# A change to a kernel

A Trainium2 kernel in raw Bass. Each change is traced through the code before it is run; then its result is given, and at the end why.

## The inputs

From the reference program:

~~~python
kernel_name = 'mk_gnn_ffn_d1_gnn_r8_44c12b'
~~~

The reference program's inputs, by name, type and shape:

~~~text
x: float32 [6250, 256]
src: int32 [106250]
dst: int32 [106250]
edge_type_400: int32 [106250]
L0_gnn_rel1: float32 [400, 256]
L0_gnn_W_in1: float32 [256, 256]
L0_gnn_W_out1: float32 [256, 256]
L0_gnn_W_loop1: float32 [256, 256]
L0_gnn_b1: float32 [256]
L0_gnn_rel2: float32 [400, 256]
L0_gnn_W_in2: float32 [256, 256]
L0_gnn_W_out2: float32 [256, 256]
L0_gnn_W_loop2: float32 [256, 256]
L0_gnn_b2: float32 [256]
L0_gnn_res: float32 [1]
L0_gnn_mu_w: float32 [256, 256]
L0_gnn_mu_b: float32 [256]
L0_ffn_Wr: float32 [256, 8]
L0_ffn_br: float32 [8]
L0_ffn_W1: float32 [8, 256, 512]
L0_ffn_b1: float32 [8, 512]
L0_ffn_W2: float32 [8, 512, 256]
L0_ffn_b2: float32 [8, 256]
L0_ffn_gamma: float32 [256]
L0_ffn_beta: float32 [256]
~~~

## The kernel

This version passes the check below. Parts that the changes do not touch are left out, as marked.

~~~python
from contextlib import ExitStack
import concourse.bass as bass
from concourse import mybir
ALU = mybir.AluOpType
ACT = mybir.ActivationFunctionType
F32 = mybir.dt.float32
I32 = mybir.dt.int32
U32 = mybir.dt.uint32
F32R = mybir.dt.float32r
AX_X = mybir.AxisListType.X
ds = bass.ds
P = 128
NODES, DIM = 6250, 256
DC = DIM // P
CHUNK = 2 * P
CHUNKS = -(-NODES // CHUNK)
NODES_PAD = CHUNKS * CHUNK
EDGES = 106250
HALF = EDGES // 2
GROUP = 4
RING = 16
GROUPS_IN_RING = RING // GROUP
TILES_HALF = -(-HALF // (P * RING)) * RING
TILES = 2 * TILES_HALF
GROUPS = TILES // GROUP
STEPS = TILES // RING
WIN = 64
HOT_ACT = 2
WINDOWS = -(-NODES // WIN)
ACC_W = NODES_PAD
assert NODES - 1 + WIN <= ACC_W
FAR = 16384
RELS = 400
FULL = RELS // P
REST = RELS - FULL * P
RCHUNKS = FULL + 1
assert 0 < REST and 2 * REST <= P
HID = 512
HC = HID // P
EXPERTS = 8
TOP = 2
EPS = 1e-5
BUFS = 4
CAPACITY = float(-(-NODES * 5 // (4 * EXPERTS)))
def wait_past(eng, sem, value):
    if not isinstance(value, int) or value > 0:
        eng.wait_ge(sem, value)
def wait_apart(eng, sem, value, passed):
    if not isinstance(value, int) or value > 0:
        eng.wait_ge(sem, value)
        eng.sem_inc(passed, 1)
def over_chunks(eng, *stages, ring=2):
    def turn(c, step, q):
        for lag, stage in stages:
            if not isinstance(c, int) or 0 <= c - lag < CHUNKS:
                stage(c - lag, (q - lag) % ring, step + (q - lag) // ring)
    last = max(lag for lag, _ in stages)
    assert last <= ring
    apart = 2 if last else 1
    for c in range(apart * ring):
        turn(c, c // ring, c % ring)
    with eng.Fori(apart, CHUNKS // ring) as i:
        for q in range(ring):
            turn(ring * i + q, i, q)
    for c in range(CHUNKS // ring * ring, CHUNKS + last):
        turn(c, c // ring, c % ring)
class Scope:
    def __init__(self, nc, ctx, name):
        self.nc, self.ctx, self.name = nc, ctx, name
    def sb(self, name, shape, dt=F32):
        return self.ctx.enter_context(self.nc.sbuf_tensor(f"{self.name}_{name}", shape, dt))
    def ps(self, name, shape, dt=F32):
        return self.ctx.enter_context(self.nc.psum_tensor(f"{self.name}_{name}", shape, dt))
    def sem(self, name):
        return self.ctx.enter_context(self.nc.semaphore(f"{self.name}_{name}"))
def rows_of(dram, c):
    return dram[ds(c * CHUNK, CHUNK), :].rearrange("(j p) d -> p j d", p=P)
def product(pe, out, a, b, first=True, last=True):
    pe.matmul(out, a[1], b[0], start=first, stop=False)
    pe.matmul(out, a[0], b[1], start=False, stop=False)
    return pe.matmul(out, a[0], b[0], start=False, stop=last)
def phase_setup(nc, K, x, dst_tiles, res, emb, emb_t):
    with ExitStack() as ctx:
        s = Scope(nc, ctx, "set")
        dst_i = s.sb("dst_i", [P, TILES], I32)
        neg = s.sb("neg", [P, TILES])
        real = s.sb("real", [P, TILES])
        row_max = s.sb("row_max", [P, 2, GROUPS])
        group_max = s.sb("group_max", [P, 2, GROUPS])
        gmin = group_max[:, 0]
        gmax = group_max[:, 1]
        half_at = s.sb("half_at", [P, GROUPS])
        acc_at = s.sb("acc_at", [P, GROUPS])
        span = s.sb("span", [P, GROUPS])
        span_max = s.sb("span_max", [P, 1])
        x_rows = s.sb("x_rows", [P, BUFS, 2, DIM])
        e_rows = s.sb("e_rows", [P, BUFS, 2, DIM])
        e_t = s.sb("e_t", [P, BUFS, DC, CHUNK])
        stats = s.sb("stats", [P, BUFS, 2, 6])
        mv = s.sb("mv", [P, BUFS, 2, 2])
        rstd = s.sb("rstd", [P, BUFS, 2])
        tr = [s.ps(f"tr{b}", [P, DC, CHUNK]) for b in range(BUFS)]
        dst_in = s.sem("dst_in")
        res_in = s.sem("res_in")
        consts = s.sem("consts")
        zeroed = s.sem("zeroed")
        chain = s.sem("chain")
        reduced = s.sem("reduced")
        x_in = [s.sem(f"x_in{b}") for b in range(BUFS)]
        stats_done = s.sem("stats_done")
        mv_done = s.sem("mv_done")
        rstd_done = s.sem("rstd_done")
        emb_done = s.sem("emb_done")
        tr_done = s.sem("tr_done")
        copied = s.sem("copied")
        stored = [s.sem(f"stored{b}") for b in range(BUFS)]
        passed = s.sem("passed")
        block = ctx.enter_context(nc.Block())
        @block.sync
        def _(sp):
            sp.dma_start(dst_i[:], dst_tiles).then_inc(dst_in, 16)
            sp.dma_start(K["res"][:], res.partition_broadcast(P)).then_inc(res_in, 16)
            def load(c, b, n):
                wait_past(sp, emb_done, c + 1 - BUFS)
                sp.dma_start(x_rows[:, b], rows_of(x, c)).then_inc(x_in[b], 16)
            def store(c, b, n):
                sp.wait_ge(emb_done, c + 1)
                sp.dma_start(rows_of(emb, c), e_rows[:, b]).then_inc(stored[b], 16)
                sp.wait_ge(copied, c + 1)
                sp.dma_start(emb_t[ds(c, 1)].rearrange("o p f -> p (o f)"),
                             e_t[:, b].rearrange("p k n -> p (k n)")).then_inc(stored[b], 16)
            over_chunks(sp, (0, load), (3, store), ring=BUFS)
            sp.wait_ge(res_in, 16)
            for b in range(BUFS):
                sp.wait_ge(stored[b], 32 * -(-(CHUNKS - b) // BUFS))
        @block.gpsimd
        def _(pool):
            pool.memset(K["ident"][:], 0.0).then_inc(consts, 1)
            pool.memset(K["ones_r"][:].bitcast(F32), 1.0).then_inc(consts, 1)
            pool.iota(K["type_of"][:], [[P, RCHUNKS]], base=0, channel_multiplier=1,
                      allow_small_or_imprecise_dtypes=True).then_inc(consts, 1)
            pool.memset(K["minus_half"][:], -0.5).then_inc(consts, 1)
            pool.memset(K["eps"][:], EPS).then_inc(consts, 1)
            pool.memset(K["zeros"][:], 0.0).then_inc(consts, 1)
            pool.iota(K["node_iota"][:], [[1, WIN]], base=0, channel_multiplier=0,
                      allow_small_or_imprecise_dtypes=True).then_inc(consts, 1)
            pool.iota(half_at[:], [[ACC_W, 2], [0, GROUPS // 2]], base=0, channel_multiplier=0,
                      allow_small_or_imprecise_dtypes=True).then_inc(consts, 1)
            pool.wait_ge(consts, 8)
            pool.affine_select(out=K["ident"][:], in_=K["ident"][:], compare_op=ALU.not_equal, fill=1.0,
                               base=0, pattern=[[-1, P]], channel_multiplier=1).then_inc(consts, 1)
            pool.wait_ge(chain, 5)
            pool.partition_all_reduce(group_max[:].rearrange("p h g -> p (h g)"),
                                      row_max[:].rearrange("p h g -> p (h g)"), P,
                                      bass.bass_isa.ReduceOp.max).then_inc(reduced, 1)
            def inverse_deviation(c, b, n):
                pool.wait_ge(mv_done, 2 * c + 2)
                wait_past(pool, emb_done, c + 1 - BUFS)
                pool.tensor_tensor(rstd[:, b], mv[:, b, :, 1], K["eps"][:], ALU.add).then_inc(rstd_done, 1)
                pool.wait_ge(rstd_done, 2 * c + 1)
                pool.tensor_tensor(rstd[:, b], rstd[:, b], K["minus_half"][:, 0:2], ALU.pow).then_inc(rstd_done, 1)
            over_chunks(pool, (0, inverse_deviation), ring=BUFS)
        @block.vector
        def _(dve):
            dve.wait_ge(dst_in, 16)
            dve.tensor_copy(K["dst"][:], dst_i[:]).then_inc(chain, 1)
            dve.wait_ge(chain, 1)
            dve.tensor_scalar(neg[:], K["dst"][:], -1.0, None, ALU.mult).then_inc(chain, 1)
            dve.scalar_tensor_tensor(real[:], K["dst"][:], float(FAR), K["dst"][:],
                                     ALU.is_lt, ALU.mult).then_inc(chain, 1)
            dve.wait_ge(chain, 3)
            for h, v in enumerate((neg, real)):
                dve.tensor_reduce(row_max[:, h], v[:].rearrange("p (g t) -> p g t", t=GROUP), AX_X,
                                  ALU.max).then_inc(chain, 1)
            def moments(c, b, n):
                dve.wait_ge(x_in[b], 16 * (n + 1))
                for j in range(2):
                    dve.bn_stats(stats[:, b, j], x_rows[:, b, j]).then_inc(stats_done, 1)
                wait_past(dve, emb_done, c + 1 - BUFS)
                for j in range(2):
                    wait_apart(dve, stats_done, 2 * c + 1 + j, passed)
                    dve.bn_aggr(mv[:, b, j], stats[:, b, j]).then_inc(mv_done, 1)
            def normalize(c, b, n):
                dve.wait_ge(rstd_done, 2 * c + 2)
                wait_past(dve, stored[b], 32 * n)
                wait_past(dve, tr_done, c + 1 - BUFS)
                for j in range(2):
                    ins = dve.tensor_scalar(e_rows[:, b, j], x_rows[:, b, j], mv[:, b, j, 0:1],
                                            rstd[:, b, j:j + 1], ALU.subtract, ALU.mult)
                ins.then_inc(emb_done, 1)
            over_chunks(dve, (0, moments), (1, normalize), ring=BUFS)
            dve.wait_ge(reduced, 1)
            dve.wait_ge(consts, 9)
            dve.tensor_tensor(span[:], gmax, gmin, ALU.add).then_inc(chain, 1)
            dve.tensor_tensor(K["dst_rel"][:].rearrange("p (g t) -> p g t", t=GROUP),
                              K["dst"][:].rearrange("p (g t) -> p g t", t=GROUP),
                              gmin.unsqueeze(2).to_broadcast([P, GROUPS, GROUP]), ALU.add).then_inc(chain, 1)
            dve.tensor_scalar(K["base"][:], gmin, -1.0, None, ALU.mult).then_inc(chain, 1)
            dve.tensor_tensor(acc_at[:], half_at[:], gmin, ALU.subtract).then_inc(chain, 1)
            dve.tensor_copy(K["half_at"][:], half_at[:]).then_inc(chain, 1)
            dve.wait_ge(chain, 10)
            dve.tensor_copy(K["acc_at"][:], acc_at[:]).then_inc(chain, 1)
            dve.tensor_reduce(span_max[:], span[:], AX_X, ALU.max).then_inc(chain, 1)
            dve.wait_ge(chain, 12)
            dve.tensor_copy(K["span"][:], span_max[:]).then_inc(chain, 1)
            dve.tensor_scalar(K["type_of"][32:64, FULL:], K["type_of"][32:64, FULL:], -32.0, None,
                              ALU.add).then_inc(chain, 1)
            dve.wait_ge(chain, 14)
            dve.tensor_scalar(K["minus_type"][:], K["type_of"][:], -1.0, None, ALU.mult).then_inc(chain, 1)
        @block.tensor
        def _(pe):
            pe.wait_ge(consts, 9)
            def transpose(c, b, n):
                pe.wait_ge(emb_done, c + 1)
                wait_past(pe, copied, c + 1 - BUFS)
                for k in range(DC):
                    for j in range(2):
                        ins = pe.transpose(tr[b][:, k, j * P:(j + 1) * P],
                                           e_rows[:, b, j, k * P:(k + 1) * P], K["ident"][:])
                ins.then_inc(tr_done, 1)
            over_chunks(pe, (0, transpose), ring=BUFS)
        @block.scalar
        def _(act):
            def copy(c, b, n):
                act.wait_ge(tr_done, c + 1)
                wait_past(act, stored[b], 32 * n)
                act.copy(e_t[:, b], tr[b][:]).then_inc(copied, 1)
            def clear(c, b, n):
                for h in range(2):
                    act.copy(K["acc"][:, ds(h * ACC_W + c * CHUNK, CHUNK), :], K["zeros"][:]).then_inc(zeroed, 1)
                act.copy(K["deg"][:, ds(c * CHUNK, CHUNK)], K["zeros"][:, :, 0]).then_inc(zeroed, 1)
            act.wait_ge(consts, 8)
            over_chunks(act, (0, copy), (0, clear), ring=BUFS)
def over_groups(eng, *stages):
    def turn(i, q):
        for lag, stage in stages:
            step = i + (q - lag) // GROUPS_IN_RING
            g = GROUPS_IN_RING * i + q - lag
            if not isinstance(g, int) or 0 <= g < GROUPS:
                stage(g, (q - lag) % GROUPS_IN_RING, step)
    for i in range(2):
        for q in range(GROUPS_IN_RING):
            turn(i, q)
    with eng.Fori(2, STEPS) as i:
        for q in range(GROUPS_IN_RING):
            turn(i, q)
    for t in range(max(lag for lag, _ in stages)):
        turn(STEPS + t // GROUPS_IN_RING, t % GROUPS_IN_RING)
def phase_edges(nc, K, layer, nodes, rel, src_idx, types):
    first = layer == 0
    with ExitStack() as ctx:
        s = Scope(nc, ctx, f"edge{layer}")
        rel_hi = s.sb("rel_hi", [P, RCHUNKS, DIM], F32R)
        rel_lo = s.sb("rel_lo", [P, FULL, DIM], F32R)
        typ = s.sb("typ", [P, 2, GROUP * P], I32)
        hot = s.sb("hot", [P, 2, RCHUNKS, GROUP * P], F32R)
        xg = s.sb("xg", [P, RING, DIM])
        rel_sb = xg[:, RING - RCHUNKS:RING, :]
        m_hi = s.sb("m_hi", [P, 2, GROUP, DIM + 2], F32R)
        m_lo = s.sb("m_lo", [P, 2, GROUP, DIM], F32R)
        sel = s.sb("sel", [P, RING, P], F32R)
        sums_sb = s.sb("sums_sb", [WIN, 2, DIM + 2])
        src_i = s.sb("src_i", [P, 2, RING // 2], I32)
        shifted = s.sb("shifted", [P, GROUP])
        win_base = s.sb("win_base", [P, 1])
        rg = [s.ps(f"rg{b}", [P, GROUP, DIM]) for b in range(2)]
        sums = [s.ps(f"sums{b}", [P, DIM + 2]) for b in range(2)]
        sums_t = [s.ps(f"sums_t{b}", [P, DC + 1, WIN]) for b in range(2)]
        rel_zero = s.sem("rel_zero")
        rel_in = s.sem("rel_in")
        rel_split = s.sem("rel_split")
        src_in = [s.sem(f"src_in{b}") for b in range(2)]
        typ_in = [s.sem(f"typ_in{b}") for b in range(2)]
        gathered = [s.sem(f"gathered{q}") for q in range(GROUPS_IN_RING)]
        hot_done = s.sem("hot_done")
# ... lines 276 to 293 left out
        passed = s.sem("passed")
        block = ctx.enter_context(nc.Block())
        @block.sync
        def _(sp):
            def load(g, q, i):
                if q % 2 == 0:
                    for k in (q, q + 1):
                        wait_past(sp, gathered[k], 16 * GROUP * i)
                    sp.dma_start(src_i[:, q // 2], src_idx[ds(2 * i + q // 2, 1)].rearrange("o p k -> p (o k)"))\
                      .then_inc(src_in[q // 2], 16)
                wait_past(sp, hot_done, g - 1)
                wait_past(sp, hot_act, g - 1)
                sp.dma_start(typ[:, q % 2], types[ds(g * GROUP * P, GROUP * P)].partition_broadcast(P))\
                  .then_inc(typ_in[q % 2], 16)
            over_groups(sp, (0, load))
        @block.gpsimd
        def _(pool):
            def gather(g, q, i):
                if isinstance(g, int) and g == GROUPS_IN_RING - 1:
                    pool.wait_ge(rel_split, 3)
                wait_apart(pool, lo_done, g + 1 - GROUPS_IN_RING, passed)
                if q % 2 == 0:
                    wait_apart(pool, src_in[q // 2], 16 * (i + 1), passed)
                for t in range(GROUP * q, GROUP * (q + 1)):
                    at = src_i[:, t // (RING // 2), t % (RING // 2):t % (RING // 2) + 1]
                    pool.indirect_dma_start(xg[:, t, :], None, nodes,
                                            bass.IndirectOffsetOnAxis(ap=at, axis=0)).then_inc(gathered[q], 16)
            over_groups(pool, (0, gather))
# ... lines 322 to 328 left out
            def high(g, q, i):
                act.wait_ge(messages, g + 1)
                wait_past(act, summed, g - 1)
                act.copy(m_hi[:, q % 2, :, 0:DIM], xg[:, GROUP * q:GROUP * (q + 1), :]).then_inc(hi_done, 1)
            def one_hot(g, q, i):
                act.wait_ge(typ_in[q % 2], 16 * ((2 * i + q // 2) + 1))
                wait_past(act, rel_done, g - 1)
                for c in range(HOT_ACT):
                    act.activation(hot[:, q % 2, c], typ[:, q % 2], ACT.Abs,
                                   bias=K["minus_type"][:, c:c + 1]).then_inc(distances, 1)
                for c in range(HOT_ACT):
                    act.wait_ge(distances, HOT_ACT * g + c + 1)
                    ins = act.activation(hot[:, q % 2, c], hot[:, q % 2, c].bitcast(F32), ACT.Relu,
                                         bias=1.0, scale=-1.0)
                ins.then_inc(hot_act, 1)
            def copy_sums(g, q, i):
                act.wait_ge(summed, g + 1)
                wait_past(act, turned, g - 1)
                act.copy(sums_sb[:, q % 2], sums[q % 2][0:WIN, :]).then_inc(sums_copied, 1)
# ... lines 348 to 353 left out
        def _(dve):
# ... lines 355 to 366 left out
            def one_hot(g, q, i):
                dve.wait_ge(typ_in[q % 2], 16 * ((2 * i + q // 2) + 1))
                wait_past(dve, rel_done, g - 1)
                for c in range(HOT_ACT, RCHUNKS):
                    ins = dve.tensor_scalar(hot[:, q % 2, c], typ[:, q % 2], K["type_of"][:, c:c + 1], None,
                                            ALU.is_equal)
                ins.then_inc(hot_done, 1)
            def message(g, q, i):
                at = slice(GROUP * q, GROUP * (q + 1))
                dve.wait_ge(gathered[q], 16 * GROUP * (i + 1))
                dve.wait_ge(rel_done, g + 1)
                dve.tensor_tensor(xg[:, at, :], xg[:, at, :], rg[q % 2][:], ALU.mult).then_inc(messages, 1)
            def low(g, q, i):
                dve.wait_ge(hi_done, g + 1)
                wait_past(dve, summed, g - 1)
                dve.tensor_tensor(m_lo[:, q % 2], xg[:, GROUP * q:GROUP * (q + 1), :],
                                  m_hi[:, q % 2, :, 0:DIM].bitcast(F32),
                                  ALU.subtract).then_inc(lo_done, 1)
            def select(out, dst):
                return dve.tensor_tensor(out, K["node_iota"][:].unsqueeze(1).to_broadcast([P, GROUP, WIN]),
                                         dst.unsqueeze(2).to_broadcast([P, GROUP, WIN]), ALU.is_equal)
            def add(b, base, acc_at, added, counted):
                part = K["acc"][:, ds(acc_at, WIN), :]
                dve.tensor_tensor(part, part, sums_t[b][:, 0:DC, :].rearrange("p k n -> p n k"),
                                  ALU.add).then_inc(added, 1)
                if first:
                    part = K["deg"][:, ds(base, WIN)]
                    dve.tensor_tensor(part, part, sums_t[b][:, DC, :], ALU.add).then_inc(counted, 1)
            def short():
                def one_window(g, q, i):
                    wait_past(dve, summed, g + 1 - GROUPS_IN_RING)
                    select(sel[:, GROUP * q:GROUP * (q + 1), 0:WIN],
                           K["dst_rel"][:, ds(GROUP * g, GROUP)]).then_inc(selected, 1)
                def add_window(g, q, i):
                    base = dve.value_load(K["base"][0:1, ds(g, 1)], min_val=0, max_val=ACC_W - WIN) if first else None
                    acc_at = dve.value_load(K["acc_at"][0:1, ds(g, 1)], min_val=0, max_val=2 * ACC_W - WIN)
                    dve.wait_ge(turned, g + 1)
                    wait_past(dve, acc_added, g)
                    if first:
                        wait_past(dve, deg_added, g)
                    add(q % 2, base, acc_at, acc_added, deg_added)
# ... lines 408 to 433 left out
        def _(pe):
            pe.wait_ge(rel_split, 3)
            pe.wait_ge(filled, 3)
            def relation_rows(g, q, i):
                pe.wait_ge(hot_done, g + 1)
                pe.wait_ge(hot_act, g + 1)
                wait_past(pe, messages, g - 1)
                for t in range(GROUP):
                    for c in range(RCHUNKS):
                        for part in (rel_hi, rel_lo) if c < FULL else (rel_hi,):
                            ins = pe.matmul(rg[q % 2][:, t, :], hot[:, q % 2, c, t * P:(t + 1) * P], part[:, c, :],
                                            start=(c == 0 and part is rel_hi), stop=(c == FULL))
                ins.then_inc(rel_done, 1)
            def short():
                def one_window(g, q, i):
                    pe.wait_ge(selected, g + 1)
                    pe.wait_ge(lo_done, g + 1)
                    wait_past(pe, sums_copied, g - 1)
                    for t in range(GROUP):
                        lhs = sel[:, GROUP * q + t, :]
                        pe.matmul(sums[q % 2][:], lhs, m_hi[:, q % 2, t, :], start=(t == 0), stop=False)
                        ins = pe.matmul(sums[q % 2][:, 0:DIM], lhs, m_lo[:, q % 2, t, :], start=False,
                                        stop=(t == GROUP - 1))
                    ins.then_inc(summed, 1)
# ... lines 458 to 471 left out
            def long():
                def sum_window(q):
                    for k in range(DC):
                        for part in (m_hi, m_lo):
                            for t in range(GROUP):
                                ins = pe.matmul(sums_t[0][:, k, :], part[:, q % 2, t, k * P:(k + 1) * P],
                                                sel[:, GROUP * q + t, 0:WIN], start=(part is m_hi and t == 0),
                                                stop=(part is m_lo and t == GROUP - 1))
                    if first:
                        for t in range(GROUP):
                            ins = pe.matmul(sums_t[0][:, DC, :], K["ones_r"][:], sel[:, GROUP * q + t, 0:WIN],
                                            start=(t == 0), stop=(t == GROUP - 1))
                    return ins
                def all_windows(g, q, i):
                    wait_apart(pe, lo_done, g + 1, passed)
                    with pe.Fori(0, WINDOWS) as w:
                        pe.wait_ge(win_selected, g * WINDOWS + w + 1)
                        pe.wait_ge(win_added, g * WINDOWS + w + 1)
                        if first:
                            pe.wait_ge(win_deg, g * WINDOWS + w + 1)
                        sum_window(q).then_inc(win_summed, 1)
                    pe.wait_ge(win_added, (g + 1) * WINDOWS + 1)
                    pe.sem_inc(summed, 1)
# ... lines 495 to 500 left out
def phase_dense(nc, K, layer, prev_t, next_t, next_rows, W_in, W_out, W_loop, b, tail=None):
    first = layer == 0
    with ExitStack() as ctx:
        s = Scope(nc, ctx, f"dense{layer}")
        w_sb = s.sb("w", [P, 3, DC, DIM])
        b_sb = s.sb("b", [P, DC])
# ... lines 507 to 525 left out
            cleared = s.sem("cleared")
# ... lines 527 to 551 left out
        def part(k, c):
            return K["ln_parts"][:, k, ds(c, 1)].rearrange("p o k n -> p (o k) n")
        def copies(c):
            return DC * (c + 1) + (DC if isinstance(c, int) and (c + 1) * CHUNK > NODES else 0)
        block = ctx.enter_context(nc.Block())
        @block.sync
        def _(sp):
# ... lines 559 to 565 left out
            def load(c, b, n):
                wait_past(sp, h_done, c - 1)
                sp.dma_start(prev[:, b].rearrange("p k n -> p (k n)"),
                             prev_t[ds(c, 1)].rearrange("o p f -> p (o f)")).then_inc(prev_in[b], 16)
                if not first:
                    wait_past(sp, x2_done, c - 1)
                    sp.dma_start(xb[:, b], rows_of(x, c)).then_inc(x_in[b], 16)
            def store_t(c, b, n):
                sp.wait_ge(h_done, c + 1)
                sp.dma_start(next_t[ds(c, 1)].rearrange("o p f -> p (o f)"),
                             h_t[:, b].rearrange("p k n -> p (k n)")).then_inc(t_out[b], 16)
            def store_rows(c, b, n):
                sp.wait_ge(rows_done, c + 1)
                sp.dma_start(rows_of(next_rows, c), rows[:, b]).then_inc(rows_out[b], 16)
            def store_x2(c, b, n):
                sp.wait_ge(x2_done, c + 1)
                sp.dma_start(rows_of(x2_dram, c), x2[:, b]).then_inc(x2_out[b], 16)
                sp.wait_ge(rows_done, c + 1)
                sp.dma_start(rows_of(xl_dram, c), rows[:, b]).then_inc(rows_out[b], 16)
# ... lines 585 to 593 left out
        def _(pool):
            if first:
                def clear(c, b, n):
                    pool.wait_ge(scaled_done, 2 * c + 2)
                    for h in range(2):
                        pool.tensor_copy(K["acc"][:, ds(h * ACC_W + c * CHUNK, CHUNK), :], K["zeros"][:]).then_inc(cleared, 1)
                over_chunks(pool, (0, clear))
                return
            pool.wait_ge(w_in, 16 * n_w)
            def add_bias(c, b, n):
                pool.wait_ge(x_in[b], 16 * (n + 1))
                pool.tensor_tensor(xb[:, b], xb[:, b], mub_sb[:].unsqueeze(1).to_broadcast([P, 2, DIM]),
                                   ALU.add).then_inc(xb_done, 1)
            def inverse_deviation(c, b, n):
                pool.wait_ge(mv_done, 2 * c + 2)
                wait_past(pool, rows_done, c - 1)
                pool.tensor_tensor(rstd[:, b], mv[:, b, :, 1], K["eps"][:], ALU.add).then_inc(rstd_done, 1)
                pool.wait_ge(rstd_done, 2 * c + 1)
                pool.tensor_tensor(rstd[:, b], rstd[:, b], K["minus_half"][:, 0:2], ALU.pow).then_inc(rstd_done, 1)
            def columns_low(c, b, n):
                pool.wait_ge(cols_done, copies(c))
                pool.wait_ge(cols_hi, c + 1)
                pool.tensor_tensor(part(1, c), cols[:, b], part(0, c).bitcast(F32),
                                   ALU.subtract).then_inc(cols_lo, 1)
# ... lines 618 to 633 left out
            def residual(c, b, n):
                dve.wait_ge(tanh_done, 2 * c + 2)
                if first:
                    wait_past(dve, tr_done, c - 1)
                    wait_past(dve, t_out[b], 16 * n)
                else:
                    wait_past(dve, mu_done, c - 1)
                dve.scalar_tensor_tensor(h_t[:, b], th[:, b], K["res"][:, 0:1], prev[:, b], ALU.mult,
                                         ALU.add).then_inc(h_done, 1)
# ... lines 643 to 681 left out
            def to_rows(c, b, n):
                pe.wait_ge(h_done, c + 1)
                wait_past(pe, rows_done, c - 1)
                for j in range(2):
                    for k in range(DC):
                        ins = pe.transpose(tr[b][:, j, k * P:(k + 1) * P], h_t[:, b, k, j * P:(j + 1) * P],
                                           K["ident"][:])
                ins.then_inc(tr_done, 1)
            def project(c, b, n):
                pe.wait_ge(h_done, c + 1)
                wait_past(pe, x2_done, c - 1)
                for j in range(2):
                    for k in range(DC):
                        ins = pe.matmul(mu[b][:, j, :], h_t[:, b, k, j * P:(j + 1) * P], mu_sb[:, k, :],
                                        start=(k == 0), stop=(k == DC - 1))
                ins.then_inc(mu_done, 1)
            def to_columns(c, b, n):
                pe.wait_ge(rows_done, c + 1)
                wait_past(pe, cols_hi, c - 1)
                for k in range(DC):
                    for j in range(2):
                        ins = pe.transpose(tr[b][:, k, j * P:(j + 1) * P], rows[:, b, j, k * P:(k + 1) * P],
                                           K["ident"][:])
                ins.then_inc(tr_done, 1)
# ... lines 706 to 712 left out
            def tanh(c, b, n):
                act.wait_ge(lin_done, c + 1)
                wait_past(act, h_done, c - 1)
                for m in range(DC):
                    act.activation(th[:, b, m], lin[b][:, m, :], ACT.Tanh, bias=b_sb[:, m:m + 1]).then_inc(tanh_done, 1)
            def copy_rows(c, b, n):
                act.wait_ge(tr_done, c + 1)
                wait_past(act, rows_out[b], 16 * n)
                act.copy(rows[:, b], tr[b][:]).then_inc(rows_done, 1)
            def copy_columns(c, b, n):
                act.wait_ge(tr_done, c + 1)
                wait_past(act, cols_lo, c - 1)
                whole = not isinstance(c, int) or (c + 1) * CHUNK <= NODES
                real = CHUNK if whole else NODES - c * CHUNK
                for k in range(DC):
                    act.activation(cols[:, b, k, 0:real], tr[b][:, k, 0:real], ACT.Copy,
                                   accum_out=K["node_sums"][:, k, ds(c, 1)]).then_inc(cols_done, 1)
                    if not whole:
                        act.copy(cols[:, b, k, real:], tr[b][:, k, real:]).then_inc(cols_done, 1)
                act.copy(part(0, c), tr[b][:]).then_inc(cols_hi, 1)
# ... lines 733 to 736 left out
def phase_ffn(nc, K, x2_dram, xl_dram, Wr, br, W1, b1, W2, b2, gamma, beta, out):
    with ExitStack() as ctx:
        s = Scope(nc, ctx, "ffn")
        U = TOP * HC
        area = K["in_deg"][:]
        used = 0
        def carve(*shape, part):
            nonlocal used
            size = 1
            for n in shape:
                size *= n
            at = part[:, used:used + size]
            used += size
            names = " ".join("abc"[:len(shape)])
            return at.rearrange(f"p ({names}) -> p {names}", **dict(zip("abc", shape[:-1])))
        w1 = [carve(TOP, DC, HID, part=area) for _ in range(2)]
        w2 = [carve(TOP, HC, DIM, part=area), s.sb("w2_lo", [P, TOP, HC, DIM], F32R)[:]]
# ... lines 754 to 812 left out
        passed = s.sem("passed")
        block = ctx.enter_context(nc.Block())
        @block.sync
        def _(sp):
# ... lines 817 to 830 left out
            def load(c, b, n):
                wait_past(sp, o_done, c - 1)
                sp.dma_start(xl[:, b], rows_of(xl_dram, c)).then_inc(rows_in[b], 16)
                sp.dma_start(x2[:, b], rows_of(x2_dram, c)).then_inc(rows_in[b], 16)
            def store(c, b, n):
                sp.wait_ge(o_done, c + 1)
                sp.dma_start(rows_of(out, c), o[:, b]).then_inc(stored[b], 16)
# ... lines 838 to 844 left out
            def add_bias(c, b, n):
                pool.wait_ge(rows_in[b], 32 * (n + 1))
                pool.tensor_tensor(xl[:, b], xl[:, b], affine[:, 2].unsqueeze(1).to_broadcast([P, 2, DIM]),
                                   ALU.add).then_inc(biased, 1)
                pool.tensor_tensor(x2[:, b], x2[:, b], affine[:, 1].unsqueeze(1).to_broadcast([P, 2, DIM]),
                                   ALU.add).then_inc(biased, 1)
            def inverse_deviation(c, b, n):
                pool.wait_ge(mv_done, 2 * c + 2)
                wait_past(pool, z_done, 2 * c - 2)
                pool.tensor_tensor(rstd[:, b], mv[:, b, :, 1], K["eps"][:], ALU.add).then_inc(rstd_done, 1)
                pool.wait_ge(rstd_done, 2 * c + 1)
                pool.tensor_tensor(rstd[:, b], rstd[:, b], K["minus_half"][:, 0:2], ALU.pow).then_inc(rstd_done, 1)
            over_chunks(pool, (0, add_bias), (0, inverse_deviation))
        @block.vector
        def _(dve):
            links = 0
            def link(ins):
                nonlocal links
                links += 1
                ins.then_inc(routed, 1)
                dve.wait_ge(routed, links)
# ... lines 866 to 871 left out
            def softmax(turn):
                link(dve.tensor_reduce(one[:, 0:1], lg[:], AX_X, ALU.max))
                dve.tensor_scalar(lg[:], lg[:], one[:, 0:1], None, ALU.subtract).then_inc(shifted, 1)
                dve.wait_ge(exp_done, turn)
                link(dve.tensor_reduce(one[:, 1:2], ex[:], AX_X, ALU.add))
                link(dve.reciprocal(one[:, 2:3], one[:, 1:2]))
                link(dve.tensor_scalar(rw[:], ex[:], one[:, 2:3], None, ALU.mult))
# ... lines 879 to 902 left out
            def low(half):
                def stage(c, b, n):
                    dve.wait_ge(hid_hi, 2 * c + half + 1)
                    at = slice(half * U // 2, (half + 1) * U // 2)
                    dve.tensor_tensor(hid[1][:, b, at], full[:, half], hid[0][:, b, at].bitcast(F32),
                                      ALU.subtract).then_inc(hid_lo, 1)
                return stage
            def moments(c, b, n):
                dve.wait_ge(down_done, c + 1)
                dve.wait_ge(biased, 2 * c + 2)
                dve.tensor_tensor(y[:, b], down[b][:], xl[:, b], ALU.add).then_inc(y_done, 1)
                dve.wait_ge(y_done, c + 1)
                for j in range(2):
                    dve.bn_stats(stats[:, b, j], y[:, b, j]).then_inc(stats_done, 1)
                for j in range(2):
                    wait_apart(dve, stats_done, 2 * c + 1 + j, passed)
                    dve.bn_aggr(mv[:, b, j], stats[:, b, j]).then_inc(mv_done, 1)
            def finish(c, b, n):
                dve.wait_ge(rstd_done, 2 * c + 2)
                for j in range(2):
                    dve.tensor_scalar(y[:, b, j], y[:, b, j], mv[:, b, j, 0:1], rstd[:, b, j:j + 1],
                                      ALU.subtract, ALU.mult).then_inc(z_done, 1)
                dve.wait_ge(z_done, 2 * c + 2)
                dve.tensor_tensor(y[:, b], y[:, b], affine[:, 0].unsqueeze(1).to_broadcast([P, 2, DIM]),
                                  ALU.mult).then_inc(g_done, 1)
                dve.wait_ge(g_done, c + 1)
                wait_past(dve, stored[b], 16 * n)
                dve.tensor_tensor(o[:, b], y[:, b], x2[:, b], ALU.add).then_inc(o_done, 1)
# ... lines 931 to 939 left out
            def widen(c, b, n):
                for u in range(U):
                    wait_past(pe, gelu_done, U * c + u - 3)
                    for k in range(DC):
                        ins = product(pe, up[u % 4][:, 0:CHUNK],
                                      [w[:, u // HC, k, (u % HC) * P:(u % HC + 1) * P] for w in w1],
                                      [K["ln_parts"][:, part, ds(c, 1), k].rearrange("p o n -> p (o n)") for part in range(2)],
                                      k == 0, k == DC - 1)
                    ins.then_inc(up_done, 1)
            def narrow(c, b, n):
                pe.wait_ge(hid_lo, 2 * c + 2)
                wait_past(pe, y_done, c - 1)
                if isinstance(c, int) and c == 0:
                    pe.wait_ge(w2_split, 2)
                for j in range(2):
                    for u in range(U):
                        ins = product(pe, down[b][:, j, :], [h[:, b, u, j * P:(j + 1) * P] for h in hid],
                                      [w[:, u // HC, u % HC] for w in w2],
                                      u == 0, u == U - 1)
                ins.then_inc(down_done, 1)
            over_chunks(pe, (0, widen), (1, narrow))
        @block.scalar
        def _(act):
# ... lines 963 to 971 left out
            def gelu(half):
                def stage(c, b, n):
                    wait_past(act, hid_lo, 2 * c + half - 1)
                    for v in range(U // 2):
                        u = half * U // 2 + v
                        act.wait_ge(up_done, U * c + u + 1)
                        act.activation(full[:, half, v], up[u % 4][:, 0:CHUNK], ACT.Gelu,
                                       bias=b1_sb[:, u // HC, u % HC:u % HC + 1]).then_inc(gelu_done, 1)
                return stage
            def high(half):
                def stage(c, b, n):
                    act.wait_ge(gelu_done, U * c + (half + 1) * U // 2)
                    wait_past(act, down_done, c - 1)
                    act.copy(hid[0][:, b, half * U // 2:(half + 1) * U // 2], full[:, half]).then_inc(hid_hi, 1)
                return stage
            over_chunks(act, (0, gelu(0)), (1, high(1)), (0, gelu(1)), (0, high(0)))
def build(nc, a, out):
    emb = nc.dram_tensor("emb", [NODES_PAD, DIM], F32, kind="Internal").ap()
    emb_t = nc.dram_tensor("emb_t", [CHUNKS, P, DC * CHUNK], F32, kind="Internal").ap()
    h = nc.dram_tensor("h", [NODES_PAD, DIM], F32, kind="Internal").ap()
    h_t = nc.dram_tensor("h_t", [CHUNKS, P, DC * CHUNK], F32, kind="Internal").ap()
    x2 = nc.dram_tensor("x2", [NODES_PAD, DIM], F32, kind="Internal").ap()
    xl = nc.dram_tensor("xl", [NODES_PAD, DIM], F32, kind="Internal").ap()
    with ExitStack() as ctx:
        K = {}
        def keep(name, shape, dt=F32):
            K[name] = ctx.enter_context(nc.sbuf_tensor(name, shape, dt))
# ... lines 999 to 1014 left out
        with ExitStack() as edge_tables:
            for name, shape, dt in (("dst", [P, TILES], F32), ("dst_rel", [P, TILES], F32),
                                    ("base", [P, GROUPS], I32), ("acc_at", [P, GROUPS], I32),
                                    ("half_at", [P, GROUPS], I32), ("span", [P, 1], I32)):
                K[name] = edge_tables.enter_context(nc.sbuf_tensor(name, shape, dt))
# ... lines 1020 to 1028 left out
def kernel(**inputs):
# ... lines 1030 to 1033 left out
    def by_tiles(v, fill):
        out = np.full((2, TILES_HALF * P), fill, v.dtype)
        out[:, :HALF] = v.reshape(2, HALF)
        return out.reshape(TILES, P)
    x = np.zeros((NODES_PAD, DIM), arrays["x"].dtype)
    x[:NODES] = arrays["x"]
# ... lines 1040 to 1046 left out
    for name, v in arrays.items():
        feeds[f"in_{name}"] = v
        args[name] = nc.dram_tensor(f"in_{name}", v.shape, mybir.dt.from_np(v.dtype), kind="ExternalInput").ap()
    out = nc.dram_tensor("out", [NODES_PAD, DIM], F32, kind="ExternalOutput").ap()
    build(nc, args, out)
    r = run_bass_kernel_spmd(nc, [feeds], core_ids=[0])
    return r.results[0]["out"][:NODES]
~~~

## The check

Each version is built for the chip and then run in the instruction-level simulator with its race detector on. The run must end, and the outputs must be finite and agree with the reference within bounds. A version can fail by a data race, a semaphore race, a deadlock, NaN or inf, wrong values, a read of memory that it has not written, or a refusal by the build. The simulator fills memory that was never written with NaN and refuses most reads of bytes that still belong to an earlier tile.

## Change 1, to the kernel above

~~~diff
--- before.py
+++ after.py
@@ -67,12 +67,18 @@
 class Scope:
     def __init__(self, nc, ctx, name):
         self.nc, self.ctx, self.name = nc, ctx, name
+        self.sems = []
+        ctx.callback(self.free)
+    def free(self):
+        self.nc.clear_and_free_semaphores(self.sems)
+        self.nc.all_engine_barrier()
     def sb(self, name, shape, dt=F32):
         return self.ctx.enter_context(self.nc.sbuf_tensor(f"{self.name}_{name}", shape, dt))
     def ps(self, name, shape, dt=F32):
         return self.ctx.enter_context(self.nc.psum_tensor(f"{self.name}_{name}", shape, dt))
     def sem(self, name):
-        return self.ctx.enter_context(self.nc.semaphore(f"{self.name}_{name}"))
+        self.sems.append(self.nc.alloc_semaphore(f"{self.name}_{name}"))
+        return self.sems[-1]
 def rows_of(dram, c):
     return dram[ds(c * CHUNK, CHUNK), :].rearrange("(j p) d -> p j d", p=P)
 def product(pe, out, a, b, first=True, last=True):
~~~

### Trace

1. The diff has two hunks, both in `Scope`.
 - `__init__` gains `self.sems = []` and `ctx.callback(self.free)`. `free` calls `clear_and_free_semaphores(self.sems)` and then `all_engine_barrier()`.
 - `sem` now takes `alloc_semaphore` with the same name string and appends the handle, where it entered `nc.semaphore` on the stack.
 - Every semaphore of setup, edges, dense and ffn is touched. No tensor, shape, bank, wait value or index changes.

2. When does `free` run? An `ExitStack` unwinds last in, first out. In `phase_setup` the order of entry is `s = Scope(nc, ctx, "set")`, then the `s.sb` and `s.ps` tensors, then `block = ctx.enter_context(nc.Block())`. The callback is registered inside `Scope.__init__`, so it is the first entry. Unwinding closes the Block, releases PSUM and SBUF, and last calls `free`. The clear is therefore emitted after the whole block, not before its instructions. `phase_edges`, `phase_dense` and `phase_ffn` open with the same pair of lines.

3. Is the list complete at that time? `self.sems` is read when `free` runs, not when it is registered. List comprehensions such as `x_in = [s.sem(f"x_in{b}") for b in range(BUFS)]` append 4 handles each. The conditional `cleared = s.sem("cleared")` appends only when it is reached. `return self.sems[-1]` returns the handle just appended, so no two names receive one semaphore. Names keep the scope prefix, so `set_passed` and `edge0_passed` differ.

4. Can semaphores run out? One scope holds its semaphores until its own exit, and the exit frees them all. In setup: 4 `x_in`, 4 `stored`, and 13 single ones (`dst_in`, `res_in`, `consts`, `zeroed`, `chain`, `reduced`, `stats_done`, `mv_done`, `rstd_done`, `emb_done`, `tr_done`, `copied`, `passed`), 21 in all. The Trainium skill gives 256 per core. The printed lists of the other phases are of the same order, and the scopes follow one another.

5. Could a new phase use a number before it is cleared? Take a number that setup used for `dst_in` (final value 16) and that edges takes as another. In edges, an engine that started early could increment it, and the clear would wipe that count; or a wait could pass on the old 16. `self.nc.all_engine_barrier()` stands after the clear in `free`, before any instruction of the next phase is emitted. No engine enters the next phase until the clearing engine reaches the barrier, so this side closes.

6. Could the clear come before an old wait or increment? No barrier is written ahead of `clear_and_free_semaphores`. The last waits of the sync program in setup are `sp.wait_ge(stored[b], 32 * -(-(CHUNKS - b) // BUFS))`. With CHUNKS = 25 these are 224 for b = 0 and 192 for b = 1, 2, 3. Pool ends with `inverse_deviation(24)`, earlier than `normalize(24)` on the vector queue and the last stores. If Pool did the clearing with nothing in between, `rstd_done` could be wiped before vector waits for 50, and vector would hang. What prevents that is the end of the Block: its exit has to join the five engine programs before code after it. That join is builder code that is not printed, so the order rests on it.

7. Is the same join needed for increments with no waiter? `zeroed` gets 3 increments per chunk from ScalarE, 75 in all, and nobody waits on it. By the Trainium skill's PSUM page, an increment attached to an engine instruction fires on its completion, and a drain, unlike a trailing nop, waits for the engine to go idle. A join by plain nops would leave the last `clear` copies in flight. The printed lines do not show which form the Block's exit takes, so this remains the open risk.

8. Are DMA increments settled? In setup `dst_in` is waited for by vector, `res_in` and `stored` by sync, `x_in` by `moments`. In edges `gathered[q]` is met by `message` at `16 * GROUP * (i + 1)`, and `typ_in` by both `one_hot` stages. Their full counts are consumed before those engines end. The closing waits of dense and ffn are in left-out lines, and nothing is assumed from them.

9. Does data between phases lose an order? The semaphores carry no value across phases; `emb`, `K["acc"]` and the rest cross at the Block's end, and the new barrier only adds order.

10. Weighing: allocation, list, lifetime and the following barrier hold together. The riskiest access is the clear itself against waits and late increments of the finished Block; the unwinding order places it after the Block, and the trailing barrier closes the other side. A semaphore race is the first alternative should the Block's exit not drain. The forecast is a pass.

Verdict before the run: it passes the check (chance of passing: 75 in 100).

### Result

The version passed the check.

## Why change 1 passed

A near version failed with a semaphore race:

~~~text
SemaphoreRace: SP (I-834) increments semaphore 103:edge0_src_in0 from 0 to 16 but is not ordered after Pool (I-830), which cleared it: on hardware the increment may land before that and be discarded.
~~~

From that version to this one:

~~~diff
--- before.py
+++ after.py
@@ -72,4 +72,5 @@
     def free(self):
         self.nc.clear_and_free_semaphores(self.sems)
+        self.nc.all_engine_barrier()
     def sb(self, name, shape, dt=F32):
         return self.ctx.enter_context(self.nc.sbuf_tensor(f"{self.name}_{name}", shape, dt))
~~~

The clear is the place where this could most easily break. `Scope.__init__` registers `ctx.callback(self.free)` before any tensor or the Block is entered, so the stack unwinds it last. `clear_and_free_semaphores(self.sems)` therefore follows the phase's block, and the freed semaphores can be reused in the next scope. An engine that has already left the old block could then increment a reused semaphore before the clear lands.

`self.nc.all_engine_barrier()`, written directly after the clear in `free`, keeps this right: every engine passes it before its first instruction of the next phase.

The near version lacks only that line. Its message names Pool (I-830) as the clearing engine and SP (I-834) as the one that increments `edge0_src_in0` from 0 to 16. The increment likely belongs to the first `src_i` load in `phase_edges`, issued on `sp`, which is not ordered after the clear.

The rule comes from the message: an increment not ordered after a clear may land first and be discarded. What orders the clear after the old block's waits and increments is not printed, and is likely the Block's exit; the run raised no fault there. Hardware: not run. The earlier kernel held each semaphore with `nc.semaphore`, whose exit is not printed either.

The trace in hindsight. The forecast was right. Step 5 decided it: it describes an early increment wiped by the clear and names the trailing barrier, which the near run confirms. Step 1 says "The diff has two hunks"; there is one hunk with two changed places. Step 4 says "The printed lists of the other phases are of the same order"; dense prints only `cleared`, ffn only `passed`, and the edges list prints 13 with a gap, so that step rested on left-out lines. The counts of 21, 224, 192, 50 and 75 recount correctly.

Steps 6 and 7 rested on the unseen Block exit. The pass settles that allocation did not run out and, for the simulator only, that nothing was flagged between that exit and the clear.

To carry over. When a change clears and frees semaphores between phases, check both sides of the clear: that the old block has ended and its DMA increments are settled before it, and that a barrier after it holds every engine back from incrementing a reused semaphore.
